# A change to a kernel

A Trainium2 kernel in raw Bass. Each change is traced through the code before it is run; then its result is given, and at the end why.

## The reference

~~~python
import numpy as np
import jax
import jax.numpy as jnp
def _softmax(x, axis=-1):
    return jax.nn.softmax(x, axis=axis)
def _gelu(x):
    return jax.nn.gelu(x, approximate=True)
def _silu(x):
    return jax.nn.silu(x)
def _sigmoid(x):
    return jax.nn.sigmoid(x)
def _layernorm(x, axis=-1, eps=1e-05):
    m = jnp.mean(x, axis=axis, keepdims=True)
    v = jnp.var(x, axis=axis, keepdims=True)
    return (x - m) / jnp.sqrt(v + eps)
def _scatter_add(tgt, idx, src, axis=0):
    return tgt.at[idx].add(src)
def _segment_sum(src, seg, n):
    return jax.ops.segment_sum(src, seg, n)
kernel_name = 'mk_seq_preln_d1_jaxref_r4_d5dede'
def setup_inputs(seed: int=0):
    np.random.seed(seed)
    _w = jnp.asarray
    def _L0_attn_setup():
        import math
        import jax, jax.numpy as jnp
        import numpy as np
        D_MODEL = 256
        N_HEADS = 16
        HEAD_DIM = D_MODEL // N_HEADS
        B, L = (1, 1024)
        def _slopes(n_heads):
            ratio = 2.0 ** (-8.0 / n_heads)
            return jnp.asarray([ratio ** (i + 1) for i in range(n_heads)], dtype=jnp.float32)
        key = jax.random.key(seed)
        ks = jax.random.split(key, 5)
        scale = 1.0 / math.sqrt(D_MODEL)
        return {'x': jax.random.normal(ks[0], (B, L, D_MODEL), dtype=jnp.float32), 'q_w': jax.random.normal(ks[1], (D_MODEL, D_MODEL), dtype=jnp.float32) * scale, 'k_w': jax.random.normal(ks[2], (D_MODEL, D_MODEL), dtype=jnp.float32) * scale, 'v_w': jax.random.normal(ks[3], (D_MODEL, D_MODEL), dtype=jnp.float32) * scale, 'o_w': jax.random.normal(ks[4], (D_MODEL, D_MODEL), dtype=jnp.float32) * scale}
    _L0_attn_in = _L0_attn_setup()
    def _L0_ffn_setup():
        import jax, jax.numpy as jnp
        import numpy as np
        B, S, D, F, E = (8, 256, 256, 1024, 8)
        EPS = 1e-05
        key = jax.random.key(seed)
        ks = jax.random.split(key, 4)
        s = 0.02
        return {'input_features': jax.random.normal(ks[0], (B, S, D), jnp.float32), 'centroids': jax.random.normal(ks[1], (E, D), jnp.float32) * 0.1, 'ln_g': jnp.ones((E, D), jnp.float32), 'ln_b': jnp.zeros((E, D), jnp.float32), 'w1': jax.random.normal(ks[2], (E, D, F), jnp.float32) * s, 'b1': jnp.zeros((E, F), jnp.float32), 'w2': jax.random.normal(ks[3], (E, F, D), jnp.float32) * s, 'b2': jnp.zeros((E, D), jnp.float32)}
    _L0_ffn_in = _L0_ffn_setup()
    _d = {'L0_attn_x': _L0_attn_in['x'], 'L0_attn_q_w': _L0_attn_in['q_w'], 'L0_attn_k_w': _L0_attn_in['k_w'], 'L0_attn_v_w': _L0_attn_in['v_w'], 'L0_attn_o_w': _L0_attn_in['o_w'], 'L0_ffn_centroids': _L0_ffn_in['centroids'], 'L0_ffn_ln_g': _L0_ffn_in['ln_g'], 'L0_ffn_ln_b': _L0_ffn_in['ln_b'], 'L0_ffn_w1': _L0_ffn_in['w1'], 'L0_ffn_b1': _L0_ffn_in['b1'], 'L0_ffn_w2': _L0_ffn_in['w2'], 'L0_ffn_b2': _L0_ffn_in['b2']}
    _x0 = _d['L0_attn_x']
    _d['L0_attn_x'] = jax.random.normal(jax.random.fold_in(jax.random.key(seed), 1), (4, 1024, 256), dtype=_x0.dtype)
    del _x0
    return _d
def reference(L0_attn_x, L0_attn_q_w, L0_attn_k_w, L0_attn_v_w, L0_attn_o_w, L0_ffn_centroids, L0_ffn_ln_g, L0_ffn_ln_b, L0_ffn_w1, L0_ffn_b1, L0_ffn_w2, L0_ffn_b2):
    def _L0_attn_ref(x, q_w, k_w, v_w, o_w):
        import math
        import jax, jax.numpy as jnp
        import numpy as np
        D_MODEL = 256
        N_HEADS = 16
        HEAD_DIM = D_MODEL // N_HEADS
        B, L = (1, 1024)
        def _slopes(n_heads):
            ratio = 2.0 ** (-8.0 / n_heads)
            return jnp.asarray([ratio ** (i + 1) for i in range(n_heads)], dtype=jnp.float32)
        b, l, _ = x.shape
        def proj(w):
            return (x @ w).reshape(b, l, N_HEADS, HEAD_DIM).transpose(0, 2, 1, 3)
        q, k, v = (proj(q_w), proj(k_w), proj(v_w))
        scale = math.sqrt(HEAD_DIM)
        scores = jnp.einsum('bhid,bhjd->bhij', q, k) / scale
        pos = jnp.arange(l)
        distance = jnp.abs(pos[None, :] - pos[:, None]).astype(jnp.float32)
        alibi = -distance[None, :, :] * _slopes(N_HEADS)[:, None, None]
        scores = scores + alibi[None]
        causal = pos[None, :] <= pos[:, None]
        scores = jnp.where(causal[None, None], scores, -jnp.inf)
        attn = jax.nn.softmax(scores, axis=-1)
        out = jnp.einsum('bhij,bhjd->bhid', attn, v)
        out = out.transpose(0, 2, 1, 3).reshape(b, l, D_MODEL)
        return out @ o_w
    def _L0_ffn_ref(input_features, centroids, ln_g, ln_b, w1, b1, w2, b2):
        import jax, jax.numpy as jnp
        import numpy as np
        B, S, D, F, E = (8, 256, 256, 1024, 8)
        EPS = 1e-05
        x = input_features.reshape(-1, D)
        aff = jax.lax.stop_gradient(x @ centroids.T)
        eid = jnp.argmax(aff, axis=-1)
        alpha = jax.nn.sigmoid(jnp.sum(x * centroids[eid], axis=-1, keepdims=True))
        mu = jnp.mean(x, axis=-1, keepdims=True)
        var = jnp.mean((x - mu) ** 2, axis=-1, keepdims=True)
        xn = (x - mu) * jax.lax.rsqrt(var + EPS)
        xln = xn * ln_g[eid] + ln_b[eid]
        onehot = jax.nn.one_hot(eid, E, dtype=x.dtype)
        ffn = jnp.zeros_like(x)
        for e in range(E):
            h = jax.nn.relu(xln @ w1[e] + b1[e])
            ffn = ffn + onehot[:, e:e + 1] * (h @ w2[e] + b2[e])
        out = x + alpha * ffn
        return out.reshape(input_features.shape)
    x = L0_attn_x
    x = x + _L0_attn_ref(_layernorm(x, axis=-1), L0_attn_q_w, L0_attn_k_w, L0_attn_v_w, L0_attn_o_w)
    x = x + _L0_ffn_ref(_layernorm(x, axis=-1), L0_ffn_centroids, L0_ffn_ln_g, L0_ffn_ln_b, L0_ffn_w1, L0_ffn_b1, L0_ffn_w2, L0_ffn_b2)
    return x
_drawn_inputs = setup_inputs
def setup_inputs(seed=0):
    import zlib
    import numpy as np
    out = dict(_drawn_inputs(seed))
    spreads = {'L0_ffn_ln_g': (1.0, 0.6),
     'L0_ffn_ln_b': (0.0, 0.8),
     'L0_ffn_b1': (0.0, 0.41),
     'L0_ffn_b2': (0.0, 0.1)}
    factors = {}
    for name, (base, spread) in spreads.items():
        noise = np.random.default_rng([zlib.crc32(name.encode()), seed]).standard_normal(out[name].shape)
        drawn = base * np.exp(spread * noise) if base else spread * noise
        out[name] = jnp.asarray(drawn.astype(out[name].dtype))
    for name, factor in factors.items():
        out[name] = (out[name] * factor).astype(out[name].dtype)
    return out
~~~

## The kernel

This version passes the check below. Parts that the changes do not touch are left out, as marked.

~~~python
from contextlib import ExitStack
import concourse.bass as bass
from concourse import mybir
P = 128
B, L, D = 4, 1024, 256
H, HD = 16, 16
G = 4
HG = H // G
NG = B * G
KT = L // P
HALF = L // 2
F, E = 1024, 8
DC, FC = D // P, F // P
TOK = B * L
T = TOK // P
CH = TOK // HALF
TC = HALF // P
TILES = T + E - 1
LIST = TOK
LISTS = E * LIST + E * P
NO_TOKEN = 1 << 20
PK = 2 * D + 1
EPS = 1e-5
TABS = E * (FC + 3 * DC)
LOW = -3.0e38
UNROLL = 3
KS, KE = 99, 102
QPART = (0, 0, 0, 1, 1, 2)
KPART = (0, 1, 2, 0, 1, 0)
ALU = mybir.AluOpType
ACT = mybir.ActivationFunctionType
F32, BF16, I32 = mybir.dt.float32, mybir.dt.bfloat16, mybir.dt.int32
AX = mybir.AxisListType.X
STEPS = [(0, k) for k in range(4)] + [(1, k) for k in range(8)]
NS = len(STEPS)
CHUNKS = [(3, 0), (1, 0), (2, 0), (0, 0),
          (6, 1), (5, 1), (7, 0), (7, 1), (6, 0), (5, 0), (4, 0), (4, 1)]
def first_col(s):
    half, kt = STEPS[s]
    return max(kt * P - half * HALF, 0)
def chunk_cols(s):
    t, c = CHUNKS[s]
    return min(HALF, (t + 1) * P - c * HALF)
def on_diagonal(s):
    half, kt = STEPS[s]
    return kt // 4 == half
DIAG = [s for s in range(NS) if on_diagonal(s)]
def layer_kernel(nc, x, wq, wk, wv, wo, cent, ln_g, ln_b, w1, b1, w2, b2,
                 ident, identh, before, later, mask, alibi, ones, tokens, consts, out):
    ctx = ExitStack()
    def sb(name, shape, dt):
        return ctx.enter_context(nc.sbuf_tensor(name, shape, dt))
    def sem(name):
        return ctx.enter_context(nc.semaphore(name))
    with ctx:
        qk_dram = nc.dram_tensor("qk_parts", [2, 3, B * D, L], BF16).ap()
        pk_dram = nc.dram_tensor("packed_tokens", [TOK, PK], F32).ap()
        list_dram = nc.dram_tensor("expert_lists", [LISTS, 1], I32).ap()
        identF = sb("identF", [P, P], F32)
        identB = sb("identB", [P, P], BF16)
        beforeB = sb("beforeB", [P, P], BF16)
        laterB = sb("laterB", [P, P], BF16)
        onesB = sb("onesB", [P, P], BF16)
        maskF = sb("maskF", [P, HALF], F32)
        wqkv = sb("wqkv", [P, 3, DC, D], F32)
        wos = sb("wos", [P, DC, D], F32)
        tok_id = sb("tok_id", [P, T], I32)
        cst = sb("cst", [P, 96], F32)
        no_tok = sb("no_tok", [P, LISTS // P], I32)
        tabs = sb("tabs", [P, P], F32)
        tabT = sb("tabT", [P, TABS], F32)
        b2r = sb("b2r", [P, E * D], F32)
        neg_half = sb("neg_half", [P, TC], F32)
        mx = sb("mx", [P, 4, HG, TC], F32)
        nm = sb("nm", [P, 2, HG * TC], F32)
        mparts = sb("mparts", [P, 3, HG * TC], BF16)
        mrows = sb("mrows", [3 * HG * TC, 2, P], BF16)
        cum = sb("cum", [P, 2, E], F32)
        cumB = sb("cumB", [P, 2, E], BF16)
        rt = sb("rt", [P, 4, TC, E], F32)
# ... lines 81 to 95 left out
        ARENA = 43 * 1024
        arena = sb("arena", [P, ARENA], F32)
        def carve(at, shape, dt=F32):
            n = 1
            for d in shape:
                n *= d
            cols = n if dt == F32 else n // 2
            assert at + cols <= ARENA, (at, cols)
            v = arena[:, at:at + cols]
            if dt != F32:
                v = v.bitcast(dt)
            if len(shape) == 2:
                v = v.rearrange("p (a b) -> p a b", a=shape[0])
            elif len(shape) == 3:
                v = v.rearrange("p (a b c) -> p a b c", a=shape[0], b=shape[1])
            return v, at + cols
        va, p0 = carve(0, [NG * KT * 64])
        q_aug, k_aug, v_grp, probs = [], [], [], []
        for u in range(UNROLL):
            v, p0 = carve(p0, [2, HG, HALF], BF16)
            q_aug.append(v)
            v, p0 = carve(p0, [HG, L], BF16)
            k_aug.append(v)
        x_in, a0 = carve(p0, [2, TC, D])
# ... lines 120 to 122 left out
        for u in range(UNROLL):
            v, p1 = carve(p1, [HG, HALF])
            probs.append(v)
        assert a0 <= p1
        for u in range(UNROLL):
            v, p1 = carve(p1, [KT, HG, 32])
            v_grp.append(v)
        o_sb, p1 = carve(p1, [2, HALF])
        rec, p1 = carve(p1, [TC, HG])
        ao, a1 = carve(p1, [NG * KT * 64])
        parts, a0 = carve(p1, [2, 4, 3 * HALF], BF16)
        resid, a0 = carve(a0, [2, HALF])
        w1s, w2_at = carve(0, [E, DC * F])
        stage, c0 = carve(w2_at, [2, TC, D])
        aoT, c0 = carve(c0, [2, DC, HALF])
        xr, c0 = carve(c0, [2, TC, D])
        x1, c0 = carve(c0, [2, TC, D])
        ys, c0 = carve(c0, [2, TC, D])
        yT, c0 = carve(c0, [2, DC, HALF])
        assert c0 <= p1
        pks, c0 = carve(a1, [2, TC, PK])
        w2s, d0 = carve(w2_at, [E, FC * D])
        gat, d0 = carve(d0, [UNROLL, PK])
        eT, d0 = carve(d0, [UNROLL, DC, P])
        hs, d0 = carve(d0, [F])
        hT, d0 = carve(d0, [FC, P])
        yo, d0 = carve(d0, [UNROLL, 2 * D])
        ps = ctx.enter_context(nc.psum_tensor("ps", [P, 8, HALF], F32))
        weights_in = sem("weights_in")
        CONSTS = 14
        const_in = sem("const_in")
        apart = sem("apart")
        fill = sem("fill")
        tab_ready, tab_sb = sem("tab_ready"), sem("tab_sb")
        lists_clear = sem("lists_clear")
        x_got = [sem(f"x_got{f}") for f in range(2)]
        stats = sem("stats")
        var_s = sem("var_s")
        rstd_s = sem("rstd_s")
        xn_s = sem("xn_s")
        xt_ready = sem("xt_ready")
        xt_sb = sem("xt_sb")
        qk_ready = sem("qk_ready")
        part1_s = sem("part1_s")
        resid_s = sem("resid_s")
        part2_s = sem("part2_s")
        part3_s = sem("part3_s")
        parts_out = [sem(f"parts_out{f}") for f in range(2)]
        v_ready = sem("v_ready")
        v_sb = sem("v_sb")
        aug_in = [sem(f"aug_in{u}") for u in range(UNROLL)]
        vg_s = sem("vg_s")
        s_ready = sem("s_ready")
        max_s = sem("max_s")
        comb_s = sem("comb_s")
        mneg_s = sem("mneg_s")
        mparts_s = sem("mparts_s")
        mt_ready = sem("mt_ready")
        mt_sb = sem("mt_sb")
        m_in = [sem(f"m_in{h}") for h in range(2)]
        st_ready = sem("st_ready")
        exp_s = sem("exp_s")
        pv_s = sem("pv_s")
        o_sb_s = sem("o_sb_s")
        ot_ready = sem("ot_ready")
        rec_s = sem("rec_s")
        ao_s = sem("ao_s")
        xr_in = [sem(f"xr_in{f}") for f in range(2)]
        w1_in, w2_in = sem("w1_in"), sem("w2_in")
        stage_s = sem("stage_s")
        at_ready, at_sb = sem("at_ready"), sem("at_sb")
        proj_ready = sem("proj_ready")
        x1_s = sem("x1_s")
        dve_chain = sem("dve_chain")
        y_s = sem("y_s")
        yn_s = sem("yn_s")
        z_s = sem("z_s")
        var_c, rstd_c = sem("var_c"), sem("rstd_c")
        stats_c = sem("stats_c")
        yt_ready, yt_sb = sem("yt_ready"), sem("yt_sb")
        aff_ready = sem("aff_ready")
# ... lines 204 to 230 left out
        AUG_DMAS = 2 * len(QPART) + 1
        def after(eng, s, value):
            if not (isinstance(value, int) and value <= 0):
                eng.wait_ge(s, value)
        def wait_apart(eng, s, value):
            after(eng, s, value)
            if not isinstance(value, int):
                eng.sem_inc(apart, 1)
        def chunks_of(eng, body):
            body(0, 0, False)
            body(0, 1, False)
            with eng.Fori(1, B - 1) as b:
                body(b, 0, False)
                body(b, 1, False)
            body(B - 1, 0, False)
            body(B - 1, 1, True)
        def groups_of(eng, body):
            body(0, 0)
            with eng.Fori(0, 4) as it:
                for i in range(UNROLL):
                    body(it * UNROLL + (1 + i), (1 + i) % UNROLL, rounds=it + 2 if i == 2 else it + 1)
            for n in range(NG - 3, NG):
                body(n, n % UNROLL)
        def tiles_of(eng, body):
            for u in range(UNROLL):
                body(u, u, 0)
            with eng.Fori(1, TILES // UNROLL - 1) as it:
                for u in range(UNROLL):
                    body(it * UNROLL + u, u, it)
            for u in range(UNROLL):
                body(TILES - UNROLL + u, u, TILES // UNROLL - 1)
        block = ctx.enter_context(nc.Block())
        @block.sync
        def _(sp):
            def load_x(b, f):
                src = x_rows[bass.ds(b * L + f * HALF, HALF), :].rearrange("(t p) d -> p t d", p=P)
                sp.dma_start(x_in[:, f], src).then_inc(x_got[f], 16)
            load_x(0, 0)
            sp.dma_start(identF[:, :], ident).then_inc(weights_in, 16)
            for i, w in enumerate((wq, wk, wv)):
                sp.dma_start(wqkv[:, i], w.rearrange("(c p) n -> p c n", p=P)).then_inc(weights_in, 16)
            load_x(0, 1)
            for at, t in ((0, b1), (E * FC, ln_g), (E * (FC + DC), ln_b), (E * (FC + 2 * DC), cent)):
                rows = t.rearrange("e (c p) -> (e c) p", p=P)
                sp.dma_start(tabs[at:at + rows.shape[0], :], rows).then_inc(weights_in, 16)
            sp.dma_start(wos[:, :, :], wo.rearrange("(c p) n -> p c n", p=P)).then_inc(const_in, 16)
            sp.dma_start(identB[:, :], identh).then_inc(const_in, 16)
            sp.dma_start(beforeB[:, :], before).then_inc(const_in, 16)
            sp.dma_start(laterB[:, :], later).then_inc(const_in, 16)
            sp.dma_start(maskF[:, :], mask).then_inc(const_in, 16)
            sp.dma_start(tok_id[:, :], tokens).then_inc(const_in, 16)
            sp.dma_start(cst[:, :], consts).then_inc(const_in, 16)
            b2row = b2.rearrange("(o e) d -> o (e d)", o=1)
            sp.dma_start(b2r[:, :], b2row.broadcast_to([P, E * D])).then_inc(const_in, 16)
            for u in range(UNROLL):
                sp.dma_start(q_aug[u][96:KS], ones.rearrange("r (f h t) -> r f h t", f=2, h=HG)).then_inc(const_in, 16)
                sp.dma_start(k_aug[u][KS:KE], ones.rearrange("r (h t) -> r h t", h=HG)).then_inc(const_in, 16)
            sp.wait_ge(fill, 1)
            sp.dma_start(list_dram.rearrange("(p c) o -> p (c o)", p=P), no_tok[:, :]).then_inc(lists_clear, 16)
            def load_group(n, u):
                for r, (a, c) in enumerate(zip(QPART, KPART)):
                    rows = slice(16 * r, 16 * r + 16)
                    q_src = qk_dram[0, a, bass.ds(n * 64, 64), :]
                    sp.dma_start(q_aug[u][rows], q_src.rearrange("(h d) (f t) -> d f h t", h=HG, f=2)
                                 ).then_inc(aug_in[u], 16)
                    k_src = qk_dram[1, c, bass.ds(n * 64, 64), :]
                    sp.dma_start(k_aug[u][rows], k_src.rearrange("(h d) t -> d h t", h=HG)
                                 ).then_inc(aug_in[u], 16)
                sp.dma_start(k_aug[u][96:99], alibi[bass.ds(n * 3, 3)]).then_inc(aug_in[u], 16)
            def chunk(b, f, last):
                if not (isinstance(b, int) and b == B - 1):
                    sp.wait_ge(xn_s, 2 * b + f + 1)
                    load_x(b + 1, f)
                for i in range(4):
                    sp.wait_ge(part3_s, 8 * b + 4 * f + i + 1)
                    dst = qk_dram[i // 2, :, bass.ds(b * D + (i % 2) * P, P), f * HALF:(f + 1) * HALF]
                    sp.dma_start(dst.rearrange("a p t -> p a t"),
                                 parts[:, f, i].rearrange("p (a t) -> p a t", a=3)).then_inc(parts_out[f], 16)
                if isinstance(b, int) and (b, f) == (0, 1):
                    for g in range(2):
                        sp.wait_ge(parts_out[g], 64)
# ... lines 312 to 316 left out
            def put_maxima(n, u, half):
                sp.wait_ge(mt_sb, 2 * n + half + 1)
                for a in range(3):
                    dst = q_aug[u][KS + a:KS + a + 1, half].rearrange("o h (t q) -> o (h t) q", q=P)
                    sp.dma_start(dst, mrows[16 * a:16 * a + 16, half, :]).then_inc(m_in[half], 16)
            def group(n, u, rounds=None):
                put_maxima(n, u, 1)
                if not (isinstance(n, int) and n + 2 >= NG):
                    after(sp, st_ready, n * 24)
                    load_group(n + 2, (u + 2) % UNROLL)
                if not (isinstance(n, int) and n + 1 >= NG):
                    put_maxima(n + 1, (u + 1) % UNROLL, 0)
            put_maxima(0, 0, 0)
            groups_of(sp, group)
            sp.wait_ge(pv_s, NS * NG)
            for f in range(2):
                sp.dma_start(xr[:, f], x_rows[f * HALF:(f + 1) * HALF, :].rearrange("(t p) d -> p t d", p=P)
# ... lines 334 to 337 left out
            def load_w2(e, halves=(0, 1)):
                c0, c1 = FC // 2 * halves[0], FC // 2 * (halves[-1] + 1)
                sp.dma_start(w2s[:, e, c0 * D:c1 * D].rearrange("p (c d) -> p c d", d=D),
                             w2[e, c0 * P:c1 * P].rearrange("(c p) d -> p c d", p=P)).then_inc(w2_in, 16)
# ... lines 342 to 374 left out
            def load_ids(k, dst, s):
                first = sp.value_load(tile_tab[0:1, 1, bass.ds(k, 1)], min_val=0, max_val=LISTS - P)
                sp.dma_start(dst[:, :], list_dram[bass.ds(first, P), :]).then_inc(s, 16)
            for u in range(UNROLL):
                load_ids(u, ids_g[u], idg_in[u])
# ... lines 380 to 384 left out
            def tile(k, u, it):
                after(sp, out_s[u], 16 * it)
                load_ids(k, ids_s[u], ids_in[u])
                if not (isinstance(k, int) and k + UNROLL >= TILES):
                    sp.wait_ge(gat_in[u], 16 * it + 16)
                    load_ids(k + UNROLL, ids_g[u], idg_in[u])
# ... lines 391 to 394 left out
        def _(pool):
            pool.memset(neg_half[:, :], -0.5)
            pool.memset(no_tok[:, :], NO_TOKEN).then_inc(fill, 1)
            pool.memset(onesB[:, :], 1.0)
            pool.memset(cum[:, 0], 0.0)
            pool.memset(cumB[:, 0], 0.0)
            for u in range(UNROLL):
                last = pool.memset(v_grp[u], 1.0)
            last.then_inc(fill, 1)
            def inv_std(f, k, s_stats, s_var, s_rstd):
                wait_apart(pool, s_stats, 2 * k)
                pool.tensor_scalar(var[:, f], mv[:, f, :, 1], EPS, None, ALU.add).then_inc(s_var, 1)
                pool.wait_ge(s_var, k)
                pool.tensor_tensor(rstd[:, f], var[:, f], neg_half[:, :], ALU.pow).then_inc(s_rstd, 1)
            inv_std(0, 1, stats, var_s, rstd_s)
            def chunk(b, f, last):
                if not last:
                    inv_std(1 - f, 2 * b + f + 2, stats, var_s, rstd_s)
                for i in range(4):
                    k = 8 * b + 4 * f + i + 1
                    pool.wait_ge(part2_s, k)
                    pool.tensor_tensor(parts[:, f, i, 2 * HALF:], resid[:, i % 2], parts[:, f, i, HALF:2 * HALF],
                                       ALU.subtract).then_inc(part3_s, 1)
            chunks_of(pool, chunk)
            def maxima_parts(n, half):
                k = 2 * n + half
                src = mx[:, 3 * half].rearrange("p h t -> p (h t)")
                v = nm[:, 0]
                r = nm[:, 1]
                if half == 0:
                    pool.wait_ge(max_s, 48 * n + 16)
                else:
                    pool.wait_ge(comb_s, n + 1)
                wait_apart(pool, mt_ready, k)
                pool.tensor_scalar(v, src, -1.0, None, ALU.mult).then_inc(mneg_s, 1)
                wait_apart(pool, mneg_s, 4 * k + 1)
                pool.tensor_copy(mparts[:, 0], v).then_inc(mneg_s, 1)
                wait_apart(pool, mneg_s, 4 * k + 2)
                pool.tensor_tensor(r, v, mparts[:, 0], ALU.subtract).then_inc(mneg_s, 1)
                wait_apart(pool, mneg_s, 4 * k + 3)
                pool.tensor_copy(mparts[:, 1], r).then_inc(mneg_s, 1)
                wait_apart(pool, mneg_s, 4 * k + 4)
                pool.tensor_tensor(mparts[:, 2], r, mparts[:, 1], ALU.subtract).then_inc(mparts_s, 1)
            def group_values(n, u):
                src = va[:, bass.ds(n * KT * 64, KT * 64)].rearrange("p (k h d) -> p k h d", k=KT, h=HG)
                pool.tensor_copy(v_grp[u][:, :, :, 0:HD], src).then_inc(vg_s, 1)
            pool.wait_ge(v_sb, 2 * CH)
            group_values(0, 0)
            maxima_parts(0, 0)
            maxima_parts(0, 1)
            def group(n, u, rounds=None):
                is_last = isinstance(n, int) and n == NG - 1
                for s in range(NS):
                    if s == 1 and not is_last:
                        wait_apart(pool, pv_s, 12 * n)
                        group_values(n + 1, (u + 1) % UNROLL)
                    if s == 5 and not is_last:
                        maxima_parts(n + 1, 0)
                if not is_last:
                    maxima_parts(n + 1, 1)
            groups_of(pool, group)
            def put_ids(j):
                f = j % 2
                pool.wait_ge(slot_s, j + 1)
                for t in range(TC):
                    pool.indirect_dma_start(
                        out=list_dram, out_offset=bass.IndirectOffsetOnAxis(ap=slot[:, f, t:t + 1], axis=0),
                        in_=slot_tok[:, f, t:t + 1], in_offset=None,
                        bounds_check=LISTS - 1, oob_is_err=False).then_inc(ids_out[f], 16)
            pool.wait_ge(lists_clear, 16)
            def add_y(j):
                f = j % 2
                pool.wait_ge(y_s, j + 1)
                if j >= 2:
                    pool.wait_ge(pk_out[f], 16 * (j // 2))
                pool.tensor_tensor(pks[:, f, :, D:2 * D], x1[:, f], ys[:, f], ALU.add).then_inc(z_s, 1)
            for j in range(CH):
                inv_std(j % 2, 2 * j + 1, stats_c, var_c, rstd_c)
# ... lines 473 to 482 left out
            def gather(u, rounds):
                wait_apart(pool, idg_in[u], 16 * rounds)
                pool.indirect_dma_start(
                    out=gat[:, u], out_offset=None, in_=pk_dram,
                    in_offset=bass.IndirectOffsetOnAxis(ap=ids_g[u][:, 0:1], axis=0),
                    bounds_check=TOK - 1, oob_is_err=False).then_inc(gat_in[u], 16)
            pool.wait_ge(packed_done, 1)
            pool.wait_ge(gat_clear, 1)
            for u in range(UNROLL):
                gather(u, 1)
            def tile(k, u, it):
                wait_apart(pool, yo_s, k + 1)
                if not (isinstance(k, int) and k + UNROLL >= TILES):
                    gather(u, it + 2)
                wait_apart(pool, ids_in[u], 16 * it + 16)
                pool.indirect_dma_start(
                    out=out_rows, out_offset=bass.IndirectOffsetOnAxis(ap=ids_s[u][:, 0:1], axis=0),
                    in_=yo[:, u, D:2 * D], in_offset=None,
                    bounds_check=TOK - 1, oob_is_err=False).then_inc(out_s[u], 16)
            tiles_of(pool, tile)
        @block.scalar
        def _(act):
            def copy_xt(k, f):
                for c in range(DC):
                    act.wait_ge(xt_ready, 2 * k + c - 1)
                    act.copy(xnT[:, f, c], ps[:, c, :]).then_inc(xt_sb, 1)
# ... lines 509 to 511 left out
            def chunk(b, f, last):
                for i in range(4):
                    act.wait_ge(qk_ready, 8 * b + 4 * f + i + 1)
                    after(act, parts_out[f], 64 * b)
                    act.activation(parts[:, f, i, 0:HALF], ps[:, 2 + i, :], ACT.Copy,
                                   scale=HD ** -0.5 if i < 2 else 1.0).then_inc(part1_s, 1)
                if not last:
                    copy_xt(2 * b + f + 2, 1 - f)
# ... lines 520 to 528 left out
            def copy_mt(n, half):
                act.wait_ge(mt_ready, 2 * n + half + 1)
                after(act, m_in[half], 48 * n)
                act.copy(mrows[:, half, :], ps[0:48, 7, 0:P // 2].bitcast(BF16)).then_inc(mt_sb, 1)
            def copy_o(n, half):
                act.wait_ge(pv_s, 12 * n + (12 if half else 4))
                after(act, ot_ready, 2 * n + half - 1)
                act.copy(o_sb[:, half], ps[:, 6, :]).then_inc(o_sb_s, 1)
            def group(n, u, rounds=None):
                static = isinstance(n, int)
                for s in range(NS):
                    c = first_col(s)
                    for p in range(2):
                        act.wait_ge(st_ready, 24 * n + 2 * s + p + 1)
                        if p == 0:
                            after(act, pv_s, 12 * n + s - 2)
                        act.activation(probs[s % 3][:, 2 * p:2 * p + 2, c:], ps[:, 2 * p:2 * p + 2, c:],
                                       ACT.Exp).then_inc(exp_s, 1)
                        if s == 1 and p == 0:
                            copy_mt(n, 1)
                            if not (static and n == 0):
                                copy_o(n - 1, 1)
                        if s == 5 and p == 0:
                            copy_o(n, 0)
                        if s == 7 and p == 0 and not (static and n == NG - 1):
                            copy_mt(n + 1, 0)
# ... lines 555 to 558 left out
            def copy_stage(j):
                f = j % 2
                if j >= 2:
                    act.wait_ge(at_ready, j - 1)
                for t in range(TC):
                    last = act.copy(stage[:, f, t].rearrange("p (g c) -> p g c", g=G), ao_v[:, j // 2, 4 * f + t])
                last.then_inc(stage_s, 1)
            def copy_at(j):
                act.wait_ge(at_ready, j + 1)
                for c in range(DC):
                    last = act.copy(aoT[:, j % 2, c], ps[:, c, :])
                last.then_inc(at_sb, 1)
            def copy_yt(j):
                act.wait_ge(yt_ready, j + 1)
                for c in range(DC):
                    last = act.copy(yT[:, j % 2, c], ps[:, 4 + c, :])
                last.then_inc(yt_sb, 1)
# ... lines 576 to 588 left out
            def expert_of(k):
                return act.value_load(tile_tab[0:1, 0, bass.ds(k, 1)], min_val=0, max_val=E - 1)
            def hidden(k):
                act.wait_ge(h_ready, 2 * k + 1)
                act.copy(hs[:, 0:HALF], ps[:, 1, :]).then_inc(h_act, 1)
# ... lines 594 to 607 left out
        def _(dve):
            def norm_stats(src, f, k, s_stats):
                for t in range(TC):
                    last = dve.bn_stats(st6[:, f, t], src[:, f, t])
                last.then_inc(s_stats, 1)
                wait_apart(dve, s_stats, 2 * k - 1)
                for t in range(TC):
                    last = dve.bn_aggr(mv[:, f, t], st6[:, f, t])
                last.then_inc(s_stats, 1)
            def normalise(dst, src, f, k, s_rstd, s_out):
                dve.wait_ge(s_rstd, k)
                for t in range(TC):
                    last = dve.tensor_scalar(dst(t), src[:, f, t], mv[:, f, t, 0:1], rstd[:, f, t:t + 1],
                                             ALU.subtract, ALU.mult)
                last.then_inc(s_out, 1)
            def layer_norm(b, f, k):
                dve.wait_ge(x_got[f], 16 * b + 16)
                norm_stats(x_in, f, k, stats)
                normalise(lambda t: xn[:, f, t], x_in, f, k, rstd_s, xn_s)
# ... lines 627 to 656 left out
            def step_maxima(n, s):
                if s == 0:
                    after(dve, mparts_s, 2 * n - 1)
                if s == 4:
                    after(dve, mparts_s, 2 * n)
                for h in range(HG):
                    maximum(n, s, h)
                if s == NS - 1:
                    dve.wait_ge(max_s, 48 * n + 48)
                    dve.tensor_tensor(mx[:, 3], mx[:, 1], mx[:, 2], ALU.max).then_inc(comb_s, 1)
            def attention_out(n, half):
                k = 2 * n + half
                src = ps[:, 7, :].rearrange("p (t h c) -> p t h c", t=TC, h=HG)
                dve.wait_ge(ot_ready, k + 1)
                dve.reciprocal(rec[:, :, :], src[:, :, :, HD]).then_inc(rec_s, 1)
                dve.wait_ge(rec_s, k + 1)
                at = n * KT * 64 + half * TC * 64
                dst = ao[:, bass.ds(at, TC * 64)].rearrange("p (t h c) -> p t h c", t=TC, h=HG)
                dve.tensor_tensor(dst, src[:, :, :, 0:HD], rec.unsqueeze(3).broadcast_to([P, TC, HG, HD]),
                                  ALU.mult).then_inc(ao_s, 1)
            dve.wait_ge(fill, 2)
            for f in range(2):
                dve.wait_ge(parts_out[f], 64 * B)
            for s in range(NS):
                step_maxima(0, s)
            def group(n, u, rounds=None):
                static = isinstance(n, int)
                for s in range(NS):
                    if not (static and n == NG - 1):
                        step_maxima(n + 1, s)
                    if s == 4 and not (static and n == 0):
                        attention_out(n - 1, 1)
                    if s == 8:
                        attention_out(n, 0)
# ... lines 691 to 693 left out
            def link(ins):
                links[0] += 1
                ins.then_inc(dve_chain, 1)
                dve.wait_ge(dve_chain, links[0])
# ... lines 698 to 709 left out
            def make_y(j):
                f = j % 2
                if j >= 2:
                    dve.wait_ge(yt_ready, j - 1)
                normalise(lambda t: ys[:, f, t], x1, f, 2 * j + 1, rstd_c, y_s)
                dve.wait_ge(y_s, j + 1)
                norm_stats(ys, f, 2 * j + 2, stats_c)
            def norm_y(j):
                f = j % 2
                if j >= 2:
                    dve.wait_ge(pk_out[f], 16 * (j // 2))
                normalise(lambda t: pks[:, f, t, 0:D], ys, f, 2 * j + 2, rstd_c, yn_s)
# ... lines 722 to 787 left out
            def expert_of(k):
                return dve.value_load(tile_tab[0:1, 0, bass.ds(k, 1)], min_val=0, max_val=E - 1)
            def scale_shift(k, u):
                e = expert_of(k)
                dve.wait_ge(et_ready, k + 1)
                for c in range(DC):
                    last = dve.tensor_scalar(eT[:, u, c], ps[:, 0, c * P:(c + 1) * P],
                                             tabT[:, bass.ds(e * DC + (E * FC + c), 1)],
                                             tabT[:, bass.ds(e * DC + (E * (FC + DC) + c), 1)], ALU.mult, ALU.add)
                last.then_inc(et_sb, 1)
            def hidden(k):
                dve.wait_ge(h_ready, 2 * k + 2)
                dve.tensor_copy(hs[:, HALF:], ps[:, 2, :]).then_inc(h_dve, 1)
# ... lines 801 to 828 left out
        def _(pe):
            def transpose(dst, src, rows=P):
                return pe.transpose(dst, src, identF[0:rows, 0:rows])
            pe.wait_ge(weights_in, 16 * 8)
            def turn(k, f):
                pe.wait_ge(xn_s, k)
                for c in range(DC):
                    for t in range(TC):
                        last = transpose(ps[:, c, t * P:(t + 1) * P], xn[:, f, t, c * P:(c + 1) * P])
                    last.then_inc(xt_ready, 1)
# ... lines 839 to 841 left out
            def chunk(b, f, last):
                k = 2 * b + f + 1
                pe.wait_ge(xt_sb, 2 * k)
                for i in range(4):
                    m = (i % 2) * P
                    after(pe, resid_s, 8 * b + 4 * f + i - 3)
                    for c in range(DC):
                        mm = pe.matmul(ps[:, 2 + i, :], wqkv[:, i // 2, c, m:m + P],
                                       xnT[:, f, c], start=(c == 0), stop=(c == DC - 1))
                    mm.then_inc(qk_ready, 1)
                if not last:
                    turn(k + 1, 1 - f)
                for w in range(2):
                    after(pe, v_sb, 4 * b + 2 * f + w - 1)
                    for t in range(2):
                        for c in range(DC):
                            at = (2 * w + t) * P
                            mm = pe.matmul(ps[:, 6 + w, t * D:(t + 1) * D], xnT[:, f, c, at:at + P],
                                           wqkv[:, 2, c, :], start=(c == 0), stop=(c == DC - 1))
                    mm.then_inc(v_ready, 1)
            chunks_of(pe, chunk)
            def score_chunk(n, u, s, h):
                t, c = CHUNKS[s]
                k = 48 * n + 4 * s + h
                after(pe, max_s, k - 1)
                pe.matmul(ps[:, 4 + h % 2, 0:chunk_cols(s)],
                          q_aug[u][0:KS, t // 4, h, (t % 4) * P:(t % 4 + 1) * P],
                          k_aug[u][0:KS, h, c * HALF:c * HALF + chunk_cols(s)],
                          start=True, stop=True).then_inc(s_ready, 1)
            def turn_maxima(n, half):
                k = 2 * n + half
                pe.wait_ge(mparts_s, k + 1)
                after(pe, mt_sb, k)
                wait_apart(pe, ao_s, 2 * n - 1 if half else 2 * n - 2)
                pe.transpose(ps[0:48, 7, 0:P // 2].bitcast(BF16), mparts.rearrange("p a c -> p (a c)"),
                             identB[:, :]).then_inc(mt_ready, 1)
            def exp_scores(n, u, s, p):
                half, kt = STEPS[s]
                c = first_col(s)
                after(pe, exp_s, 24 * n + 2 * s + p - 1)
                for h in (2 * p, 2 * p + 1):
                    mm = pe.matmul(ps[:, h, c:], k_aug[u][0:KE, h, kt * P:(kt + 1) * P],
                                   q_aug[u][0:KE, half, h, c:], start=True, stop=s not in DIAG)
                    if s in DIAG:
                        mm = pe.matmul(ps[:, h, c:c + P], identB[:, :], laterB[:, :], start=False, stop=True)
                mm.then_inc(st_ready, 1)
            def values(n, u, s, part):
                half, kt = STEPS[s]
                c = first_col(s)
                mid = (c + HALF) // 2
                cols = slice(mid, HALF) if part else slice(c, mid)
                if part == 0:
                    if s == 0:
                        pe.wait_ge(vg_s, n + 1)
                    if s in (0, 4):
                        after(pe, o_sb_s, 2 * n + half)
                    pe.wait_ge(exp_s, 24 * n + 2 * s + 2)
                for h in range(HG):
                    mm = pe.matmul(ps[32 * h:32 * h + 32, 6, cols], v_grp[u][:, kt, h, :], probs[s % 3][:, h, cols],
                                   start=(kt == 0 and part == 0), stop=(s in (3, NS - 1) and part == 1))
                if part == 1:
                    mm.then_inc(pv_s, 1)
            def turn_output(n, half, mts):
                pe.wait_ge(o_sb_s, 2 * n + half + 1)
                after(pe, ao_s, 2 * n + half)
                pe.wait_ge(mt_sb, mts)
                for t in range(TC):
                    mm = transpose(ps[:, 7, t * P:(t + 1) * P], o_sb[:, half, t * P:(t + 1) * P])
                mm.then_inc(ot_ready, 1)
            pe.wait_ge(const_in, 16 * CONSTS)
            pe.wait_ge(resid_s, 4 * CH)
            pe.wait_ge(v_sb, 2 * CH)
            pe.wait_ge(aug_in[0], 16 * AUG_DMAS)
            for s in range(NS):
                for h in range(HG):
                    score_chunk(0, 0, s, h)
                if s == 6:
                    turn_maxima(0, 0)
            def group(n, u, rounds=None):
                static = isinstance(n, int)
                rounds = n // UNROLL + 1 if static else rounds
                nxt = (u + 1) % UNROLL
                is_last = static and n == NG - 1
                for s in range(NS):
                    if s == 0:
                        pe.wait_ge(m_in[0], 48 * n + 48)
                        if not is_last:
                            r = (n + 1) // UNROLL + 1 if static else (rounds + 1 if u == 2 else rounds)
                            pe.wait_ge(aug_in[nxt], 16 * AUG_DMAS * r)
                    if s == 4:
                        pe.wait_ge(m_in[1], 48 * n + 48)
                    behind = (n, u, s - 2) if s >= 2 else (n - 1, (u + 2) % UNROLL, NS - 2 + s)
                    has_values = s >= 2 or not (static and n == 0)
                    for i in range(HG):
                        if not is_last:
                            score_chunk(n + 1, nxt, s, i)
                        if i in (0, 3):
                            exp_scores(n, u, s, i // 2)
                        elif has_values:
                            values(*behind, i - 1)
                    if s == 0:
                        turn_maxima(n, 1)
                    if s == 3 and not (static and n == 0):
                        turn_output(n - 1, 1, 2 * n + 2)
                    if s == 6 and not is_last:
                        turn_maxima(n + 1, 0)
                    if s == 7:
                        turn_output(n, 0, 2 * n + 2 if is_last else 2 * n + 3)
# ... lines 950 to 954 left out
            def turn_attention(j):
                pe.wait_ge(stage_s, j + 1)
                after(pe, at_sb, j)
                for c in range(DC):
                    for t in range(TC):
                        mm = transpose(ps[:, c, t * P:(t + 1) * P], stage[:, j % 2, t, c * P:(c + 1) * P])
                mm.then_inc(at_ready, 1)
            def project(j):
                pe.wait_ge(at_sb, j + 1)
                after(pe, x1_s, 2 * j)
                for t in range(TC):
                    for c in range(DC):
                        mm = pe.matmul(ps[:, 2 + t // 2, (t % 2) * D:(t % 2 + 1) * D],
                                       aoT[:, j % 2, c, t * P:(t + 1) * P], wos[:, c, :],
                                       start=(c == 0), stop=(c == DC - 1))
                mm.then_inc(proj_ready, 1)
            def turn_y(j):
                pe.wait_ge(y_s, j + 1)
                after(pe, yt_sb, j)
                for c in range(DC):
                    for t in range(TC):
                        mm = transpose(ps[:, 4 + c, t * P:(t + 1) * P], ys[:, j % 2, t, c * P:(c + 1) * P])
                mm.then_inc(yt_ready, 1)
            cent_at = E * (FC + 2 * DC)
            centT = tabT[:, cent_at:cent_at + E * DC].rearrange("p (e c) -> p c e", c=DC)
            def affinity(j):
                pe.wait_ge(yt_sb, j + 1)
                after(pe, oh_s, j)
                for t in range(TC):
                    for c in range(DC):
                        mm = pe.matmul(ps[:, 6, t * E:(t + 1) * E],
                                       yT[:, j % 2, c, t * P:(t + 1) * P], centT[:, c, :],
                                       start=(c == 0), stop=(c == DC - 1))
                mm.then_inc(aff_ready, 1)
            def rank(j):
                f = j % 2
                pe.wait_ge(oh_s, j + 1)
                after(pe, slot_s, j)
                for t in range(TC):
                    dst = ps[:, 7, t * E:(t + 1) * E]
                    pe.matmul(dst, onesB[:, :], cumB[:, f], start=True, stop=False)
                    for q in range(t):
                        pe.matmul(dst, onesB[:, :], ohB[:, f, q], start=False, stop=False)
                    mm = pe.matmul(dst, beforeB[:, :], ohB[:, f, t], start=False, stop=True)
                mm.then_inc(rank_ready, 1)
            turn_attention(0)
            project(0)
# ... lines 1002 to 1011 left out
            rank(CH - 1)
            pe.matmul(ps[:, 6, 0:E], onesB[:, :], cumB[:, CH % 2], start=True, stop=True).then_inc(count_ready, 1)
            pe.wait_ge(table_s, 1)
            def expert_of(k):
                return pe.value_load(tile_tab[0:1, 0, bass.ds(k, 1)], min_val=0, max_val=E - 1)
            def turn_tokens(k, u, rounds):
                pe.wait_ge(gat_in[u], 16 * rounds)
                after(pe, et_sb, k)
                for c in range(DC):
                    mm = transpose(ps[:, 0, c * P:(c + 1) * P], gat[:, u, c * P:(c + 1) * P])
                mm.then_inc(et_ready, 1)
            w1_cols = w1s.rearrange("p e f -> p (e f)")
            w2_cols = w2s.rearrange("p e f -> p (e f)")
            def up(k, u):
                e = expert_of(k)
                pe.wait_ge(et_sb, k + 1)
                for half in range(2):
                    for c in range(DC):
                        mm = pe.matmul(ps[:, 1 + half, :], eT[:, u, c],
                                       w1_cols[:, bass.ds(e * (DC * F) + (c * F + half * HALF), HALF)],
                                       start=(c == 0), stop=(c == DC - 1))
                    mm.then_inc(h_ready, 1)
            def turn_hidden(k):
                for half, s in ((0, h_act), (1, h_dve)):
                    pe.wait_ge(s, k + 1)
                    for c in range(4):
                        at = half * HALF + c * P
                        mm = transpose(ps[:, 3 + half, c * P:(c + 1) * P], hs[:, at:at + P])
                    mm.then_inc(ht_ready, 1)
            def down(k, u, left, it):
                e = expert_of(k)
                for half, s in ((0, ht_act), (1, ht_dve)):
                    pe.wait_ge(s, k + 1)
                    for c in range(4 * half, 4 * half + 4):
                        mm = pe.matmul(ps[:, 5 + u, 0:D], hT[:, c], w2_cols[:, bass.ds(e * (FC * D) + c * D, D)],
                                       start=(c == 0), stop=(c == FC - 1))
                    if half == 0 and left >= 2:
                        turn_tokens(k + 2, (u + 2) % UNROLL, it + 1 if u == 0 else it + 2)
                mm.then_inc(ye_ready, 1)
            def tile(k, u, it):
                left = TILES - 1 - k if isinstance(k, int) else TILES
                turn_hidden(k)
                if left >= 1:
                    up(k + 1, (u + 1) % UNROLL)
                down(k, u, left, it)
            turn_tokens(0, 0, 1)
            pe.wait_ge(w1_in, 16 * E)
            up(0, 0)
            turn_tokens(1, 1, 1)
            pe.wait_ge(w2_in, 16 * (E + 4))
            tiles_of(pe, tile)
def shape_constants():
    import numpy as np
    bf16 = mybir.dt.np(BF16)
    eye = np.eye(P, dtype=np.float32)
    before = np.triu(np.ones((P, P), np.float32), 1).astype(bf16)
    later = np.tril(np.full((P, P), LOW, np.float32), -1).astype(bf16)
    mask = np.zeros((P, HALF), np.float32)
    mask[:, HALF - P:] = np.triu(np.full((P, P), LOW, np.float32), 1)
    slope = np.array([2.0 ** (-8.0 / H * (i + 1)) for i in range(H)], np.float32)
    rest = slope[:, None] * np.arange(L, dtype=np.float32)[None, :]
    parts = []
    for _ in range(3):
        part = rest.astype(bf16)
        parts.append(part)
        rest = rest - part.astype(np.float32)
    alibi = np.stack(parts).reshape(3, G, HG, L).transpose(1, 0, 2, 3).reshape(G * 3, HG, L)
    alibi = np.ascontiguousarray(np.tile(alibi, (B, 1, 1)))
    tokens = np.ascontiguousarray(np.arange(TOK, dtype=np.int32).reshape(T, P).T)
    row = np.zeros(96, np.float32)
    row[0:E] = E - np.arange(E)
    row[E:2 * E] = LIST * np.arange(E)
    row[16:16 + T] = P * np.arange(T)
    row[48:48 + TILES] = np.arange(TILES)
    consts = np.ascontiguousarray(np.broadcast_to(row, (P, 96)))
    return {"ident": eye, "identh": eye.astype(bf16), "before": before, "later": later, "mask": mask,
            "alibi": alibi, "ones": np.ones((3, HG * L), bf16), "tokens": tokens, "consts": consts}
_INS = ["L0_attn_x", "L0_attn_q_w", "L0_attn_k_w", "L0_attn_v_w", "L0_attn_o_w", "L0_ffn_centroids",
        "L0_ffn_ln_g", "L0_ffn_ln_b", "L0_ffn_w1", "L0_ffn_b1", "L0_ffn_w2", "L0_ffn_b2"]
def kernel(**inputs):
    import numpy as _np
    import concourse.bacc as _bacc
    from concourse import mybir as _mybir
    from concourse.bass_utils import run_bass_kernel_spmd as _run
    nc = _bacc.Bacc("TRN2", target_bir_lowering=False, num_devices=1)
    arrays, args = {}, []
    data = {name: _np.ascontiguousarray(inputs[name]) for name in _INS}
    data.update(shape_constants())
    for name, a in data.items():
        arrays[f"in_{name}_dram"] = a
        args.append(nc.dram_tensor(f"in_{name}_dram", a.shape, _mybir.dt.from_np(a.dtype), kind="ExternalInput").ap())
    args.append(nc.dram_tensor("out_0_dram", (B, L, D), _mybir.dt.float32, kind="ExternalOutput").ap())
    layer_kernel(nc, *args)
    r = _run(nc, [arrays], core_ids=[0])
    return r.results[0]["out_0_dram"]
~~~

## The check

Each version is built for the chip and then run in the instruction-level simulator with its race detector on. The run must end, and the outputs must be finite and agree with the reference within bounds. A version can fail by a data race, a semaphore race, a deadlock, NaN or inf, wrong values, a read of memory that it has not written, or a refusal by the build. The simulator fills memory that was never written with NaN and refuses most reads of bytes that still belong to an earlier tile.

## Change 1, to the kernel above

~~~diff
--- before.py
+++ after.py
@@ -46,7 +46,7 @@
     return kt // 4 == half
 DIAG = [s for s in range(NS) if on_diagonal(s)]
 def layer_kernel(nc, x, wq, wk, wv, wo, cent, ln_g, ln_b, w1, b1, w2, b2,
-                 ident, identh, before, later, mask, alibi, ones, tokens, consts, out):
+                 ident, identh, before, mask, alibi, ones, tokens, consts, out):
     ctx = ExitStack()
     def sb(name, shape, dt):
         return ctx.enter_context(nc.sbuf_tensor(name, shape, dt))
@@ -59,7 +59,6 @@
         identF = sb("identF", [P, P], F32)
         identB = sb("identB", [P, P], BF16)
         beforeB = sb("beforeB", [P, P], BF16)
-        laterB = sb("laterB", [P, P], BF16)
         onesB = sb("onesB", [P, P], BF16)
         maskF = sb("maskF", [P, HALF], F32)
         wqkv = sb("wqkv", [P, 3, DC, D], F32)
@@ -149,7 +148,7 @@
         yo, d0 = carve(d0, [UNROLL, 2 * D])
         ps = ctx.enter_context(nc.psum_tensor("ps", [P, 8, HALF], F32))
         weights_in = sem("weights_in")
-        CONSTS = 14
+        CONSTS = 13
         const_in = sem("const_in")
         apart = sem("apart")
         fill = sem("fill")
@@ -182,6 +181,7 @@
         m_in = [sem(f"m_in{h}") for h in range(2)]
         st_ready = sem("st_ready")
         exp_s = sem("exp_s")
+        causal_s = sem("causal_s")
         pv_s = sem("pv_s")
         o_sb_s = sem("o_sb_s")
         ot_ready = sem("ot_ready")
@@ -276,7 +276,6 @@
             sp.dma_start(wos[:, :, :], wo.rearrange("(c p) n -> p c n", p=P)).then_inc(const_in, 16)
             sp.dma_start(identB[:, :], identh).then_inc(const_in, 16)
             sp.dma_start(beforeB[:, :], before).then_inc(const_in, 16)
-            sp.dma_start(laterB[:, :], later).then_inc(const_in, 16)
             sp.dma_start(maskF[:, :], mask).then_inc(const_in, 16)
             sp.dma_start(tok_id[:, :], tokens).then_inc(const_in, 16)
             sp.dma_start(cst[:, :], consts).then_inc(const_in, 16)
@@ -438,6 +437,12 @@
             def group_values(n, u):
                 src = va[:, bass.ds(n * KT * 64, KT * 64)].rearrange("p (k h d) -> p k h d", k=KT, h=HG)
                 pool.tensor_copy(v_grp[u][:, :, :, 0:HD], src).then_inc(vg_s, 1)
+            def causal(n, s):
+                c = first_col(s)
+                wait_apart(pool, exp_s, 24 * n + 2 * s + 2)
+                p = probs[s % 3][:, :, c:c + P]
+                pool.affine_select(out=p, in_=p, compare_op=ALU.is_ge, fill=0.0, base=0,
+                                   pattern=[[0, HG], [1, P]], channel_multiplier=-1).then_inc(causal_s, 1)
             pool.wait_ge(v_sb, 2 * CH)
             group_values(0, 0)
             maxima_parts(0, 0)
@@ -445,13 +450,15 @@
             def group(n, u, rounds=None):
                 is_last = isinstance(n, int) and n == NG - 1
                 for s in range(NS):
-                    if s == 1 and not is_last:
+                    if s == 4 and not is_last:
                         wait_apart(pool, pv_s, 12 * n)
                         group_values(n + 1, (u + 1) % UNROLL)
                     if s == 5 and not is_last:
                         maxima_parts(n + 1, 0)
-                if not is_last:
-                    maxima_parts(n + 1, 1)
+                    if s == NS - 1 and not is_last:
+                        maxima_parts(n + 1, 1)
+                    if s in DIAG:
+                        causal(n, s)
             groups_of(pool, group)
             def put_ids(j):
                 f = j % 2
@@ -881,9 +888,7 @@
                 after(pe, exp_s, 24 * n + 2 * s + p - 1)
                 for h in (2 * p, 2 * p + 1):
                     mm = pe.matmul(ps[:, h, c:], k_aug[u][0:KE, h, kt * P:(kt + 1) * P],
-                                   q_aug[u][0:KE, half, h, c:], start=True, stop=s not in DIAG)
-                    if s in DIAG:
-                        mm = pe.matmul(ps[:, h, c:c + P], identB[:, :], laterB[:, :], start=False, stop=True)
+                                   q_aug[u][0:KE, half, h, c:], start=True, stop=True)
                 mm.then_inc(st_ready, 1)
             def values(n, u, s, part):
                 half, kt = STEPS[s]
@@ -895,7 +900,10 @@
                         pe.wait_ge(vg_s, n + 1)
                     if s in (0, 4):
                         after(pe, o_sb_s, 2 * n + half)
-                    pe.wait_ge(exp_s, 24 * n + 2 * s + 2)
+                    if s in DIAG:
+                        pe.wait_ge(causal_s, len(DIAG) * n + DIAG.index(s) + 1)
+                    else:
+                        pe.wait_ge(exp_s, 24 * n + 2 * s + 2)
                 for h in range(HG):
                     mm = pe.matmul(ps[32 * h:32 * h + 32, 6, cols], v_grp[u][:, kt, h, :], probs[s % 3][:, h, cols],
                                    start=(kt == 0 and part == 0), stop=(s in (3, NS - 1) and part == 1))
@@ -1065,7 +1073,6 @@
     bf16 = mybir.dt.np(BF16)
     eye = np.eye(P, dtype=np.float32)
     before = np.triu(np.ones((P, P), np.float32), 1).astype(bf16)
-    later = np.tril(np.full((P, P), LOW, np.float32), -1).astype(bf16)
     mask = np.zeros((P, HALF), np.float32)
     mask[:, HALF - P:] = np.triu(np.full((P, P), LOW, np.float32), 1)
     slope = np.array([2.0 ** (-8.0 / H * (i + 1)) for i in range(H)], np.float32)
@@ -1084,7 +1091,7 @@
     row[16:16 + T] = P * np.arange(T)
     row[48:48 + TILES] = np.arange(TILES)
     consts = np.ascontiguousarray(np.broadcast_to(row, (P, 96)))
-    return {"ident": eye, "identh": eye.astype(bf16), "before": before, "later": later, "mask": mask,
+    return {"ident": eye, "identh": eye.astype(bf16), "before": before, "mask": mask,
             "alibi": alibi, "ones": np.ones((3, HG * L), bf16), "tokens": tokens, "consts": consts}
 _INS = ["L0_attn_x", "L0_attn_q_w", "L0_attn_k_w", "L0_attn_v_w", "L0_attn_o_w", "L0_ffn_centroids",
         "L0_ffn_ln_g", "L0_ffn_ln_b", "L0_ffn_w1", "L0_ffn_b1", "L0_ffn_w2", "L0_ffn_b2"]
~~~

### Trace

1. The diff, hunk by hunk.
- Signature: `later` leaves `layer_kernel`.
- SBUF: `laterB` is removed.
- `CONSTS` goes from 14 to 13.
- One new semaphore, `causal_s`.
- SP: the `laterB` load is removed.
- Pool: new `causal(n, s)`, an `affine_select` in place on `probs[s % 3][:, :, c:c + P]`, which waits `exp_s` and increments `causal_s`.
- Pool `group`: `group_values` moves from s=1 to s=4, `maxima_parts(n + 1, 1)` moves inside the loop at s=11, and `causal` runs for s in `DIAG`.
- PE `exp_scores`: the masking matmul is removed and `stop=True` always.
- PE `values`: diagonal steps wait `causal_s` instead of `exp_s`.
- Host: the `later` array leaves `shape_constants`.

2. Constant loads. The remaining `const_in` increments are `wos`, `identB`, `beforeB`, `maskF`, `tok_id`, `cst` and `b2r`, which is 7, plus 2 for each of 3 `u`, which is 6. The total is 13, equal to `CONSTS`. The dictionary order `ident, identh, before, mask, alibi, ones, tokens, consts` matches the new signature. `identB` is still read by `turn_maxima`, and `LOW` is still used by `mask`.

3. The set `DIAG`. `on_diagonal` is `kt // 4 == half`, so half 0 gives s=0..3 and half 1 with kt=4..7 gives s=8..11. That is 8 entries. Count per group: `causal_s` rises by 8. PE waits `8 * n + DIAG.index(s) + 1`; for n=0, s=0 that is 1, for n=1, s=8 it is 13, for n=15, s=11 it is 128. Pool issues s in the same order, and only Pool increments the semaphore, so each wait can be met by one sequence of increments only.

4. Does the select keep the right triangle? Rows of `probs` are keys (`k_aug[... kt * P:(kt + 1) * P]` is stationary), columns are queries. Step s=1: c=128, so columns 128..255 against keys 128..255. The predicate with `channel_multiplier=-1` and pattern `[1, P]` is q - p >= 0, keep key <= query. The removed `later` was `np.tril(..., -1)`, which lowered key > query. The same triangle is dropped. The operand is [128, 4, 128] fp32 in SBUF, and Pool may read and write SBUF; the pattern counts 4 and 128 agree with it.

5. Are the `probs` accesses ordered? ACT writes slot s % 3 and `exp_s` reaches 24n+2s+2 after both halves; `causal` waits exactly that. PE reads after `causal_s`. The slot's next writer is ACT at s+3, which waits `pv_s` 12n+s+1, that is `values` of s done. That chain is ACT, Pool, PE, ACT. For non-diagonal s=4..7 the old wait on `exp_s` stays. Each Pool core works on its own partitions, so the in-place select needs nothing from another core.

6. Could the moved Pool blocks deadlock? Middle trip n=5, Pool order:
- s=0..3 `causal`, waiting `exp_s` 122, 124, 126, 128.
- s=4 waits `pv_s` 60, then writes `v_grp` for group 6.
- s=5 `maxima_parts(6, 0)` waits `max_s` 304 and `mt_ready` 12.
- s=8..10 `causal`.
- s=11 `maxima_parts(6, 1)` waits `comb_s` 7 and `mt_ready` 13, then `causal(5, 11)` waits `exp_s` 144.

`pv_s` 60 comes from `values(4, ..., 11)` at PE step 1 of group 5; it needs `causal(4, 11)`, which Pool issued at the end of its previous group. `mt_ready` 12 is `turn_maxima(5, 1)` after PE step 0, and it needs `mparts_s` 12, produced at Pool s=11 of group 4, before `causal(4, 11)`. `max_s` 304 needs score chunks 0..3 of group 6, issued in PE steps 0..3; in those steps PE waits at most `causal(5, 1)`, already behind Pool. `mt_ready` 13 comes at PE step 6, after `mparts_s` 13 from Pool s=5; by then PE has needed `causal(5, 3)` and nothing later.

7. The tail of that trip: `comb_s` 7 needs score chunk 11 of group 6, PE step 11. Before its fourth head PE passes `values(5, 9)`, which needs `causal(5, 9)`, issued before Pool's s=11. `values(5, 10)` and `values(5, 11)` belong to PE steps 0 and 1 of group 6. `vg_s` for group 6 is needed only at step 2 of group 6, well after Pool s=4 of group 5. DVE's `attention_out(5, 0)` at step 8 needs `values(5, 3)`, covered by `causal(5, 3)`. No cycle appears. For n=0 `after` drops the zero wait; for n=15 `is_last` leaves only `causal`. The PE tail that drains the last two steps is left out, but it would run through the printed `values`.

8. PSUM: with the mask matmul gone, each head's bank 0..3 takes one matmul with `start=True, stop=True`. That matmul covers columns c: and ACT reads c:. The increment hangs on the later of two heads, and matmuls complete in program order according to the Trainium skill's TensorE page. This closes.

9. What does ACT now exponentiate in the lower corner of the diagonal block? Earlier the score there held about -3e38 and `ACT.Exp` gave 0. Now ACT sees q·k/4 + slope·j - M_i unmasked. M_i is subtracted through rows `KS:KE`. Is M_i a maximum over all keys, or only causal ones? `CHUNKS` cut columns at `(t + 1) * P`, so later tiles are out, and `maskF` carries `LOW` above the diagonal in its last 128 columns. The body of `maximum` is left out, but that mask has no other evident purpose, and the reference needs the causal maximum for steep heads not to underflow. So non-causal scores may exceed M_i.

10. By how much? `alibi` has slope·j with slope 2^(-0.5) = 0.7071 for head 0, present in groups 0, 4, 8 and 12. For the first query of a 128 tile and key offset 127 the ALiBi difference is 0.7071·127 = 89.80. For offset 126, and for query 1 with key 127, it is 89.10. fp32 overflows above exp(88.72). The inputs are layer-normalised and the weights scaled by 1/16, so q and k entries have spread near 1 and q·k/4 has spread near 1. M_i is a maximum of a few such values with falling ALiBi, typically 0 to 1.5.

11. Overflow therefore needs s_ij - M_i > -1.08 at offset 127, or > -0.37 at two more pairs. With a difference of mean about -0.6 and spread about 1.3, the first alone is met roughly 6 times in 10. There are 8 tiles in each of 4 batches, so 32 tries at the corner and 64 at its neighbours. That none overflows is practically excluded. Head 1 has slope 0.5, giving 63.5, and stays finite; only head 0 crosses.

12. Where does the inf go? `probs` is carved with the default F32, so ACT writes +inf there. The select fills those corners with 0.0; a true select drops the inf, and an implementation by multiplication would make NaN. So the final outputs may stay finite, but inf has already stood in an ACT output on the way, in group 0 with its first diagonal steps at the earliest.

13. Weighing. Synchronisation, counts, masks and slots close. The only fault found is numeric: exponentiating before masking, with a causal maximum and a slope that reaches 89.8 inside one tile. It depends on the data rather than on a schedule, and is nearly certain for these inputs. The remaining doubt is whether an inf later replaced by the select is held against the run. The forecast is inf on the way, at an `Exp` over a diagonal block of head 0.

Verdict before the run: it produces NaN or inf (chance of passing: 25 in 100).

### Result

The version produced NaN or inf.

~~~text
NonfiniteError: dt.float32@ps_set:[[4096, 128], [1, 1024]]_acted has 4 nonfinite elements, 0.0030517578125%
~~~

## Trying a fix

Steps 9 to 12 found this fault. The message names `ps` at `[4096, 128], [1, 1024]` as acted on: two heads of 512 columns, one `ACT.Exp` call with `c` equal to 0. Its 4 nonfinite elements in 131072 are the 0.00305 percent. The exponent needs headroom that cancels in `rec`.

~~~diff
--- before.py
+++ after.py
@@ -426,5 +426,5 @@
                     pool.wait_ge(comb_s, n + 1)
                 wait_apart(pool, mt_ready, k)
-                pool.tensor_scalar(v, src, -1.0, None, ALU.mult).then_inc(mneg_s, 1)
+                pool.tensor_scalar(v, src, -1.0, -32.0, ALU.mult, ALU.add).then_inc(mneg_s, 1)
                 wait_apart(pool, mneg_s, 4 * k + 1)
                 pool.tensor_copy(mparts[:, 0], v).then_inc(mneg_s, 1)
~~~

Every exponent drops by 32, so 89.8 plus score noise becomes about 60, below 88.72. A causal row maximum gives exp(-32), about 1.3e-14, and the factor cancels between the values and the ones column. Terms lost to underflow lie some 55 below the maximum. Waits and space stay the same. The new risk is a second fault behind the first one, since the select and the moved Pool blocks had barely run. Chance of passing: 85 in 100.

The patched version passed the check.

The run confirms that 32 of headroom keeps each exp result finite for these inputs and that the select, the moved Pool blocks and their waits pass; it was not run on a chip. This cures the fault and keeps the whole change. The margin stays data-bound: about 31 for score differences in head 0. Given up are terms from about 55 to 87 below a row maximum. The reliance on a causal maximum, taken from step 9, rests on the left-out `maximum`.

## Why change 1 failed

The rule, from the message: the activation result itself must be finite, although `affine_select` with `fill=0.0` comes afterwards. Before the change, the matmul of `identB` with `laterB` added LOW to the later keys ahead of `ACT.Exp`, which then gave 0, so a causal row maximum was enough of a bound. On a chip (not run) harm depends on whether the select discards the inf.

The trace in hindsight. Steps 9 to 12 decided it. Recounted, the constants (7 + 6 = 13), the `causal_s` values 1, 13 and 128, and the waits of the middle trip in steps 6 and 7 hold. Step 11 is false in part: it says that overflow needs the pair at offset 127 or one of two pairs at offset 126. Those are 3 cells of head 0 in a block, and one activation covers one diagonal block of each of its two heads, yet the message counts 4. A pair at a smaller offset must have overflowed too; offset 125 gives 88.39 and needs a q·k difference of only about 0.33. Step 9 rested on the left-out body of `maximum`, and step 11's "roughly 6 times in 10" was an estimate. The message also settles the doubt in step 13: an inf that the select would later replace is held against the run. The failing run stopped at the exp; the patched version, with the same waits, passed, which bears out the synchronisation that steps 3 to 7 traced.

To carry over. When a causal mask is moved from before an exp to after it, bound the largest masked-out score minus the row maximum (here slope × 127 plus the difference of the q·k terms) against fp32 overflow at about 88.7; a later overwrite with zero does not satisfy a check on the exp's own result. A constant subtracted from the whole row gives headroom and cancels in the softmax.
